# Ordering of the shared PSUM bank pB and of the finish stage, with new marker semaphores, in a fused two-layer graph kernel

A Trainium2 kernel in raw Bass, reviewed for correctness before it was run.

## The reference

~~~python
import numpy as np
import jax
import jax.numpy as jnp
def _softmax(x, axis=-1):
    return jax.nn.softmax(x, axis=axis)
def _gelu(x):
    return jax.nn.gelu(x, approximate=True)
def _silu(x):
    return jax.nn.silu(x)
def _sigmoid(x):
    return jax.nn.sigmoid(x)
def _layernorm(x, axis=-1, eps=1e-5):
    m = jnp.mean(x, axis=axis, keepdims=True)
    v = jnp.var(x, axis=axis, keepdims=True)
    return (x - m) / jnp.sqrt(v + eps)
def _scatter_add(tgt, idx, src, axis=0):
    return tgt.at[idx].add(src)
def _segment_sum(src, seg, n):
    return jax.ops.segment_sum(src, seg, n)
kernel_name = 'mk_adj_resnorm_d2_adj_256_4e2169'
def setup_inputs(seed: int = 0):
    np.random.seed(seed)
    _w = jnp.asarray
    def _rec_inputs():
        import jax
        import jax.numpy as jnp
        _gk = jax.random.key(seed)
        x = -0.0005146 + 1 * jax.random.normal(jax.random.fold_in(_gk, 1), (8, 2048, 256), jnp.float32)
        _a = jax.random.bernoulli(jax.random.fold_in(_gk, 2), 0.0078125, (8, 2048, 2048))
        _a = jnp.logical_or(_a, jnp.swapaxes(_a, -1, -2))
        _a = jnp.logical_or(_a, jnp.eye(2048, dtype=bool))
        adj = _a.astype(jnp.int32)
        return x, adj
    x, adj = _rec_inputs()
    def _L0_gnn_setup():
        import jax, jax.numpy as jnp
        import numpy as np
        B, N, C, OUT, S = (4, 2048, 256, 256, 25)
        DENSITY = 0.008
        key = jax.random.key(seed)
        kA, kX, kW = jax.random.split(key, 3)
        A = jax.random.bernoulli(kA, DENSITY, (B, N, N)).astype(jnp.int32)
        X = jax.random.normal(kX, (B, N, C), dtype=jnp.float32)
        W = jax.random.normal(kW, (2 * C, OUT), dtype=jnp.float32) * np.float32(1.0 / np.sqrt(2 * C))
        b = jnp.zeros((OUT,), dtype=jnp.float32)
        return {'A': A, 'X': X, 'W': W, 'b': b}
    _L0_gnn_all = _L0_gnn_setup()
    _L0_gnn_in = {k: v for k, v in _L0_gnn_all.items() if k in ('W', 'b', )}
    del _L0_gnn_all
    def _L1_gnn_setup():
        import jax, jax.numpy as jnp
        import numpy as np
        B, N, D = (8, 1024, 256)
        H, HO = (4, 64)
        T = 5
        NEG = -1000000000.0
        EPS = 1e-06
        key = jax.random.key(seed)
        ks = jax.random.split(key, 6)
        nodes_embed = jax.random.normal(ks[0], (B, N, D), dtype=jnp.float32)
        node_adj = jax.random.randint(ks[1], (B, N, N), 0, T + 1)
        W = jax.random.normal(ks[2], (H, D, HO), dtype=jnp.float32) * (1.0 / np.sqrt(D))
        a_src = jax.random.normal(ks[3], (H, T, HO), dtype=jnp.float32) * 0.1
        a_dst = jax.random.normal(ks[4], (H, T, HO), dtype=jnp.float32) * 0.1
        bias = jnp.zeros((H, HO), dtype=jnp.float32)
        ln_gamma = jnp.ones((H, HO), dtype=jnp.float32)
        ln_beta = jnp.zeros((H, HO), dtype=jnp.float32)
        return {'nodes_embed': nodes_embed, 'node_adj': node_adj, 'W': W, 'a_src': a_src, 'a_dst': a_dst, 'bias': bias, 'ln_gamma': ln_gamma, 'ln_beta': ln_beta}
    _L1_gnn_all = _L1_gnn_setup()
    _L1_gnn_in = {k: v for k, v in _L1_gnn_all.items() if k in ('W', 'a_src', 'a_dst', 'bias', 'ln_gamma', 'ln_beta', )}
    del _L1_gnn_all
    return {
        "x": x,
        "adj": adj,
        "L0_gnn_W": _L0_gnn_in["W"],
        "L0_gnn_b": _L0_gnn_in["b"],
        "L1_gnn_W": _L1_gnn_in["W"],
        "L1_gnn_a_src": _L1_gnn_in["a_src"],
        "L1_gnn_a_dst": _L1_gnn_in["a_dst"],
        "L1_gnn_bias": _L1_gnn_in["bias"],
        "L1_gnn_ln_gamma": _L1_gnn_in["ln_gamma"],
        "L1_gnn_ln_beta": _L1_gnn_in["ln_beta"],
    }
def reference(x, adj, L0_gnn_W, L0_gnn_b, L1_gnn_W, L1_gnn_a_src, L1_gnn_a_dst, L1_gnn_bias, L1_gnn_ln_gamma, L1_gnn_ln_beta):
    import jax
    import jax.numpy as jnp
    def _L0_gnn_ref(A, X, W, b):
        import jax, jax.numpy as jnp
        import numpy as np
        B, N, C, OUT, S = (4, 2048, 256, 256, 25)
        DENSITY = 0.008
        mask = A != 0
        neg_inf = jnp.float32(-jnp.inf)
        pri = -jnp.arange(N, dtype=jnp.float32)
        scores = jnp.where(mask, pri, neg_inf)
        vals, idx = jax.lax.top_k(scores, S)
        valid = vals > neg_inf
        feats = jax.vmap(lambda x, i: x[i])(X, idx)
        feats = jnp.where(valid[..., None], feats, neg_inf)
        agg = feats.max(axis=2)
        degree = mask.sum(axis=-1)
        agg = jnp.where((degree <= S)[..., None], jnp.maximum(agg, 0.0), agg)
        h = jnp.concatenate([X, agg], axis=-1)
        out = jax.nn.relu(jnp.einsum('bnf,fo->bno', h, W) + b)
        return out
    def _L1_gnn_ref(nodes_embed, node_adj, W, a_src, a_dst, bias, ln_gamma, ln_beta):
        import jax, jax.numpy as jnp
        import numpy as np
        B, N, D = (8, 1024, 256)
        H, HO = (4, 64)
        T = 5
        NEG = -1000000000.0
        EPS = 1e-06
        h = jnp.einsum('bnd,hde->bhne', nodes_embed, W)
        e_src = jnp.einsum('bhne,hte->bhtn', h, a_src)
        e_dst = jnp.einsum('bhne,hte->bhtn', h, a_dst)
        n_types = a_src.shape[1]
        weight = jnp.zeros(h.shape[:2] + (h.shape[2], h.shape[2]), dtype=h.dtype)
        for t in range(n_types):
            mask = (node_adj == t + 1).astype(h.dtype)[:, None]
            weight = weight + mask * (e_src[:, :, t, :, None] + e_dst[:, :, t, None, :])
        weight = jax.nn.leaky_relu(weight, negative_slope=0.01)
        weight = jnp.where(node_adj[:, None] == 0, NEG, weight)
        attention = jax.nn.softmax(weight, axis=-1)
        dst = jnp.einsum('bhij,bhje->bhie', attention, h) + bias[None, :, None, :]
        out = jax.nn.relu(dst) + h
        mu = out.mean(axis=-1, keepdims=True)
        var = out.var(axis=-1, keepdims=True)
        out = (out - mu) / jnp.sqrt(var + EPS) * ln_gamma[None, :, None, :] + ln_beta[None, :, None, :]
        b, hh, n, e = out.shape
        return out.transpose(0, 2, 1, 3).reshape(b, n, hh * e)
    x = _layernorm(x + _L0_gnn_ref(adj, x, L0_gnn_W, L0_gnn_b), axis=-1)
    x = _layernorm(x + _L1_gnn_ref(x, adj, L1_gnn_W, L1_gnn_a_src, L1_gnn_a_dst, L1_gnn_bias, L1_gnn_ln_gamma, L1_gnn_ln_beta), axis=-1)
    return x
_drawn_inputs = setup_inputs
def setup_inputs(seed=0):
    import zlib
    import numpy as np
    out = dict(_drawn_inputs(seed))
    spreads = {'L0_gnn_b': (0.0, 0.1),
     'L1_gnn_bias': (0.0, 0.1),
     'L1_gnn_ln_gamma': (1.0, 0.2),
     'L1_gnn_ln_beta': (0.0, 0.1)}
    factors = {'L1_gnn_a_src': 3.118}
    for name, (base, spread) in spreads.items():
        noise = np.random.default_rng([zlib.crc32(name.encode()), seed]).standard_normal(out[name].shape)
        drawn = base * np.exp(spread * noise) if base else spread * noise
        out[name] = jnp.asarray(drawn.astype(out[name].dtype))
    for name, factor in factors.items():
        out[name] = (out[name] * factor).astype(out[name].dtype)
    return out
~~~

## The kernel before

This version failed with a data race:

~~~text
PsumBankConflict: PSUM bank conflict (core 0): PE WRITE(pB) and the earlier DVE READ(pB) both use PSUM bank 7, partitions 0-31, and nothing orders them: the earlier instruction is DVE instruction #148 and engine PE is only synchronized with DVE instructions through #146. Two engines may not access one 2048-byte PSUM bank within the same 32-partition quadrant at the same time, reads included and whether or not their bytes overlap (here partitions 0-127 on DVE and 0-127 on PE): the bank is one single-ported RAM per partition and the hardware does not arbitrate. On trn2 the NEFF runs to completion and NRT reports TRAINIUM_NC_ERROR_TYPE_PSUM_COLLISION (NRT_EXEC_COMPLETED_WITH_ERR, code 1004), a colliding read can return corrupted data and a colliding Activation or DVE write is mostly dropped; measured for every pairing of a PE write, an Activation read or write and a DVE read or write in one block, clean across quadrants and across banks. Order the two with a semaphore wait, or put them on different banks. (neuron-cc's scheduler fences such pairs, in a pass concourse does not run; Tile serializes the accesses to each PSUM bank.)
Prior Instruction I-5508 : DVE TensorTensor wait:S[s_topk]>=1 out=[dt.float32@key_a_set:[[128, 128], [1, 128]]] in=[dt.float32@pB_set+384:[[512, 128], [1, 128]], dt.float32@key_b_set:[[128, 128], [1, 128]]] op=AluOpType.add  update:S[s_topk]++1
[cut]
~~~

~~~python
from contextlib import ExitStack
import concourse.bass as bass
from concourse import mybir
ALU = mybir.AluOpType
ACT = mybir.ActivationFunctionType
AX = mybir.AxisListType
F32 = mybir.dt.float32
F16 = mybir.dt.float16
BF16 = mybir.dt.bfloat16
I32 = mybir.dt.int32
U32 = mybir.dt.uint32
U8 = mybir.dt.uint8
P = 128
B, N, C = 8, 2048, 256
HEADS, HO = 4, 64
HW = HO + 1
S = 25
JT = N // P
TILES = B * JT
QT = 4
IB = QT * P
QUADS = TILES // QT
BQ = JT // QT
RING = 6
WORD = 16
WORDS = N // WORD
WPT = P // WORD
NIB = 4
TOP = 32
CH = 5
CR = S // CH
HALF = JT // 2
UNITS = JT * 2
UVB = 4
BIG = 3.0e38
FIN = QT * (BQ + 1)
CHUNK_AFTER = [0, 2, 4, 5, 7]
LN0_EPS = 1e-5
HEAD_EPS = 1e-6
LEAK = 0.01
class Quad:
    def __init__(self, eng, q, first, last):
        self.eng, self.q, self.first, self.last = eng, q, first, last
    def on(self, u, lag):
        here = [0 <= QT * q + u - lag < TILES for q in (self.first, self.last)]
        assert here[0] == here[1]
        return here[0]
    def wait(self, sem, count):
        if count(self.last) <= 0:
            return
        assert count(self.first) > 0
        self.eng.wait_ge(sem, count(self.q))
def run_quads(eng, step):
    def quad(q, first, last):
        for u in range(QT):
            step(Quad(eng, q, first, last), u)
    for a, b in ((0, 1), (1, BQ), (BQ, BQ + 1), (BQ + 1, BQ + 2), (BQ + 2, QUADS - 1), (QUADS - 1, QUADS),
                 (QUADS, QUADS + 1), (QUADS + 1, QUADS + BQ), (QUADS + BQ, QUADS + BQ + 1),
                 (QUADS + BQ + 1, QUADS + BQ + 2)):
        if b == a + 1:
            quad(a, a, a)
        else:
            with eng.Fori(a, b) as q:
                quad(q, a, b - 1)
def projected(quad, u):
    return QT * quad.q + u - 1 if QT * quad.first + u <= TILES + 1 else TILES
def after(quad, u, ahead):
    return quad.q + (u + ahead) // QT, (u + ahead) % QT
class Chain:
    def __init__(self, eng, sem):
        self.eng, self.sem, self.n = eng, sem, 0
    def then(self, instruction):
        self.n += 1
        instruction.then_inc(self.sem, 1)
        self.eng.wait_ge(self.sem, self.n)
    def end(self):
        self.eng.sem_clear(self.sem)
def layers_program(nc, x, adj, w0, b0, w1, a_src, a_dst, bias1, gamma, beta,
                   c_id16, c_id32, c_pack, c_wordkey, c_nib, c_mask, c_col, c_sel, c_base, out):
    x_rows = x.rearrange("b n c -> (b n) c")
    adj_rows = adj.rearrange("b n m -> (b n) m")
    out_rows = out.rearrange("b n c -> (b n) c")
    x1_dram = nc.dram_tensor("x1_dram", (B * N, C), F32).ap()
    ctx = ExitStack()
    with ctx:
        def sb(name, shape, dt):
            return ctx.enter_context(nc.sbuf_tensor(name, shape, dt))
        def ps(name, shape, dt):
            return ctx.enter_context(nc.psum_tensor(name, shape, dt))
        def sem(name):
            return ctx.enter_context(nc.semaphore(name))
        id16 = sb("id16", [P, P], F16)
        id32 = sb("id32", [P, P], F32)
        pack = sb("pack", [P, WPT], BF16)
        wordkey = sb("wordkey", [P, WORDS], F32)
        nibkey = sb("nibkey", [P, NIB], F32)
        bitmask = sb("bitmask", [P, NIB], I32)
        colkey = sb("colkey", [P, NIB], F32)
        sel = sb("sel", [HEADS, HEADS, P], F32)
        w0_sb = sb("w0_sb", [P, 4, C], F32)
        b0_sb = sb("b0_sb", [1, C], F32)
        ones_row = sb("ones_row", [1, P], F32)
        wcat = sb("wcat", [P, 2, C + 2 * HEADS], F32)
        bias_b = sb("bias_b", [P, C], F32)
        gamma_b = sb("gamma_b", [P, C], F32)
        beta_b = sb("beta_b", [P, C], F32)
        eps0 = sb("eps0", [P, 1], F32)
        eps1 = sb("eps1", [P, 1], F32)
        rowbase = sb("rowbase", [P, TILES], F32)
        adj_sb = sb("adj_sb", [P, N], I32)
        mask_sb = sb("mask_sb", [P, N], F16)
        stage = sb("stage", [P, JT, P], BF16)
        maskT = sb("maskT", [P, RING * JT, IB], U8)
        key_a = sb("key_a", [P, WORDS], F32)
        key_b = sb("key_b", [P, WORDS], F32)
        top = sb("top", [P, TOP], F32)
        topi = sb("topi", [P, TOP], I32)
        part = sb("part", [P, TOP, NIB], I32)
        high = sb("high", [P, TOP], I32)
        value = sb("value", [P, TOP, NIB], F32)
        pad = sb("pad", [P, S], F32)
        lim = [sb(f"lim{p}", [P, 2], F32) for p in range(2)]
        idx = [sb(f"idx{p}", [P, S], U32) for p in range(2)]
        rows = sb("rows", [P, CH, CR * C], F32)
        cmax = sb("cmax", [P, CH, C], F32)
        agg = sb("agg", [P, C], F32)
        xt = [sb(f"xt{p}", [P, C], F32) for p in range(2)]
        xaT = sb("xaT", [P, 4, P], F32)
        r0 = sb("r0", [P, C], F32)
        st0 = sb("st0", [P, 6], F32)
        mv0 = sb("mv0", [P, 2], F32)
        sd0 = sb("sd0", [P, 1], F32)
        rs0 = sb("rs0", [P, 1], F32)
        x1 = [sb(f"x1_{p}", [P, C], F32) for p in range(2)]
        x1T = sb("x1T", [P, 2, P], F32)
        hs = sb("hs", [P, 2 * JT, HEADS, HW], F32)
        esT = sb("esT", [HEADS, RING * IB], F32)
        bj = sb("bj", [P, 2 * JT, HEADS], F32)
        dj = sb("dj", [P, 2 * JT, HEADS], F32)
        ndj = sb("ndj", [P, 2 * JT, HEADS], F32)
        rb = sb("rb", [P, HEADS, IB], F32)
        uv = [sb(f"uv{k}", [P, 2, IB], F32) for k in range(UVB)]
        rden = sb("rden", [P, QT, HEADS], F32)
        dst = sb("dst", [P, QT, C], F32)
        x1r = [sb(f"x1r{p}", [P, C], F32) for p in range(2)]
        oh = sb("oh", [P, C], F32)
        sth = sb("sth", [P, HEADS, 6], F32)
        mvh = sb("mvh", [P, HEADS, 2], F32)
        sdh = sb("sdh", [P, HEADS], F32)
        rsh = sb("rsh", [P, HEADS], F32)
        stf = sb("stf", [P, 6], F32)
        mvf = sb("mvf", [P, 2], F32)
        r1 = sb("r1", [P, 1], F32)
        sdf = sb("sdf", [P, 1], F32)
        rsf = sb("rsf", [P, 1], F32)
        outb = [sb(f"outb{p}", [P, C], F32) for p in range(2)]
        acc = [ps(f"acc{i}", [P, 512], F32) for i in range(QT)]
        pT = [ps(f"pT{i}", [P, HALF * P], F16) for i in range(2)]
        pA = ps("pA", [P, 512], F32)
        pB = ps("pB", [P, 512], F32)
        p_lin, p_key = pB[:, 0:C], pB[:, 384:384 + WORDS]
        p_h = pB[:, 0:C + 2 * HEADS]
        p_x1T, p_es = pA[:, 0:2 * P], pA[0:HEADS, 2 * P:3 * P]
        s_const = sem("s_const")
        s_start = sem("s_start")
        s_setup = sem("s_setup")
        s_wa = sem("s_wa")
        s_adj = sem("s_adj")
        s_x = [sem(f"s_xin{p}") for p in range(2)]
        s_mask = sem("s_mask")
        s_T = sem("s_T")
        s_stage = sem("s_stage")
        s_ring = sem("s_ring")
        s_key = sem("s_key")
        s_keyread = sem("s_keyread")
        s_topk = sem("s_topk")
        s_idx = sem("s_idx")
        s_rows = [sem(f"s_rows{c}") for c in range(CH)]
        s_rfree = sem("s_rfree")
        s_maxc = sem("s_maxc")
        s_agg = sem("s_agg")
        s_xaT = sem("s_xaT")
        s_xaE = sem("s_xaE")
        s_lin = sem("s_lin")
        s_r0 = sem("s_r0")
        s_late = sem("s_late")
        s_mv0 = sem("s_mv0")
        s_sd0 = sem("s_sd0")
        s_x1 = sem("s_x1")
        s_x1st = [sem(f"s_x1store{p}") for p in range(2)]
        s_x1T = sem("s_x1T")
        s_x1E = sem("s_x1E")
        s_h = sem("s_h")
        s_proj = sem("s_proj")
        s_ed = sem("s_ed")
        s_es = sem("s_es")
        s_rb = sem("s_rb")
        s_v = sem("s_v")
        s_u = sem("s_u")
        s_pe = sem("s_pe")
        s_blk = sem("s_blk")
        s_accfree = sem("s_accfree")
        s_norm = sem("s_norm")
        s_x1r = [sem(f"s_x1load{p}") for p in range(2)]
        s_fin = sem("s_fin")
        s_mvh = sem("s_mvh")
        s_sdh = sem("s_sdh")
        s_mvf = sem("s_mvf")
        s_sdf = sem("s_sdf")
        s_out = sem("s_out")
        s_st = [sem(f"s_st{p}") for p in range(2)]
        consts = [(id16[:], c_id16), (id32[:], c_id32), (pack[:], c_pack), (wordkey[:], c_wordkey),
                  (nibkey[:], c_nib), (bitmask[:], c_mask), (colkey[:], c_col), (sel[:], c_sel),
                  (w0_sb[:], w0.rearrange("(c p) o -> p c o", p=P)),
                  (b0_sb[:], b0.rearrange("(a n) -> a n", a=1)),
                  (bias_b[:], bias1.rearrange("h e -> (h e)").partition_broadcast(P)),
                  (gamma_b[:], gamma.rearrange("h e -> (h e)").partition_broadcast(P)),
                  (beta_b[:], beta.rearrange("h e -> (h e)").partition_broadcast(P)),
                  (rowbase[:], c_base),
                  (dst[:, 0, :].rearrange("p (h e) -> p h e", h=HEADS), a_src[:, 0, :].partition_broadcast(P)),
                  (dst[:, 1, :].rearrange("p (h e) -> p h e", h=HEADS), a_dst[:, 0, :].partition_broadcast(P)),
                  (wcat[:, 0, 0:C].rearrange("p (h e) -> p h e", h=HEADS), w1.rearrange("h (c p) e -> p c h e", p=P)[:, 0]),
                  (wcat[:, 1, 0:C].rearrange("p (h e) -> p h e", h=HEADS), w1.rearrange("h (c p) e -> p c h e", p=P)[:, 1])]
        CONST = 16 * len(consts)
        block = ctx.enter_context(nc.Block())
        @block.sync
        def _(sp):
            for dst_ap, src in consts:
                sp.dma_start(dst_ap, src).then_inc(s_const, 16)
            sp.dma_start(adj_sb[:], adj_rows[0:P, :]).then_inc(s_adj, 16)
            def step(quad, u):
                s, p = QT * quad.q + u, u % 2
                if quad.on(u, -1):
                    quad.wait(s_mask, lambda q: QT * q + u + 1)
                    sp.dma_start(adj_sb[:], adj_rows[bass.ds((s + 1) * P, P), :]).then_inc(s_adj, 16)
                if quad.on(u, 0):
                    quad.wait(s_r0, lambda q: QT * q + u - 1)
                    sp.dma_start(xt[p][:], x_rows[bass.ds(s * P, P), :]).then_inc(s_x[p], 16)
                if quad.on(u, 2):
                    quad.wait(s_x1, lambda q: QT * q + u - 1)
                    sp.dma_start(x1_dram[bass.ds((s - 2) * P, P), :], x1[p][:]).then_inc(s_x1st[p], 16)
                if quad.on(u, FIN):
                    quad.wait(s_out, lambda q: QT * q + u - FIN - 1)
                    quad.wait(s_x1st[p], lambda q: 16 * (2 * q + (u - FIN) // 2 + 1))
                    sp.dma_start(x1r[p][:], x1_dram[bass.ds((s - FIN) * P, P), :]).then_inc(s_x1r[p], 16)
                if quad.on(u, FIN + 1):
                    quad.wait(s_out, lambda q: QT * q + u - FIN)
                    sp.dma_start(out_rows[bass.ds((s - FIN - 1) * P, P), :], outb[1 - p][:]).then_inc(s_st[1 - p], 16)
            run_quads(sp, step)
            for p in range(2):
                sp.wait_ge(s_st[p], 16 * TILES // 2)
                sp.wait_ge(s_x1st[p], 16 * TILES // 2)
        @block.gpsimd
        def _(pool):
            def step(quad, u):
                if not quad.on(u, 0):
                    return
                p = u % 2
                quad.wait(s_idx, lambda q: QT * q + u + 1)
                for c in range(CH):
                    quad.wait(s_rfree, lambda q: CH * (QT * q + u) + c + 1)
                    pool.wait_ge(s_start, 1)
                    for r in range(CR):
                        k = c * CR + r
                        nc.gpsimd.indirect_dma_start(
                            rows[:, c, r * C:(r + 1) * C], None, x_rows,
                            bass.IndirectOffsetOnAxis(ap=idx[p][:, k:k + 1], axis=0)).then_inc(s_rows[c], 16)
            run_quads(pool, step)
        @block.scalar
        def _(act):
            act.wait_ge(s_const, CONST)
            act.wait_ge(s_setup, 1)
            def transposed(quad, u, g_of):
                qg, ug = after(quad, u, g_of)
                for hf in range(2):
                    quad.wait(s_T, lambda q: 2 * (QT * q + u + g_of) + hf + 1)
                    quad.wait(s_key, lambda q: QT * q + u + g_of)
                    src = pT[hf][:, :].rearrange("p (j i) -> p j i", i=P)
                    nc.scalar.activation(stage[:, hf * HALF:(hf + 1) * HALF, :], src, ACT.Copy).then_inc(s_stage, 1)
                    quad.wait(s_blk, lambda q: q + (u + g_of) // QT + 1)
                    nc.scalar.activation(maskT[:, bass.ds(qg % RING * JT + hf * HALF, HALF), ug * P:(ug + 1) * P],
                                         src, ACT.Copy).then_inc(s_ring, 1)
            def relu_units(quad, u, part):
                par = (quad.q - BQ) // BQ % 2 * JT
                for n in range(part * 4, part * 4 + 4):
                    jt, hh, k = QT * u + n // 2, n % 2, n % UVB
                    quad.wait(s_pe, lambda q: UNITS * (q - BQ) + 8 * u + n - UVB + 1)
                    for i in range(2):
                        h = 2 * hh + i
                        last = nc.scalar.activation(uv[k][:, i, :], rb[:, h, :], ACT.Relu,
                                                    bias=ndj[:, bass.ds(par + jt, 1), h], scale=bj[:, bass.ds(par + jt, 1), h])
                    last.then_inc(s_v, 1)
            def step(quad, u):
                s, p = QT * quad.q + u, u % 2
                if quad.on(u, -1):
                    transposed(quad, u, 1)
                att = quad.on(u, QT * BQ)
                if att and u == 0:
                    for h in range(HEADS):
                        quad.wait(s_es, lambda q: HEADS * (q - BQ) + h + 1)
                        nc.scalar.activation(rb[:, h, :], pA[:, :], ACT.Exp, scale=1.0 - LEAK).then_inc(s_rb, 1)
                    act.wait_ge(s_rb, HEADS * (quad.q - BQ + 1))
                if quad.on(u, 1):
                    quad.wait(s_xaT, lambda q: QT * q + u)
                    quad.wait(s_lin, lambda q: QT * q + u - 1)
                    nc.scalar.activation(xaT[:, :, :], pA[:, :].rearrange("p (c i) -> p c i", c=4), ACT.Copy).then_inc(s_xaE, 1)
                if att:
                    act.wait_ge(s_proj, projected(quad, u))
                    relu_units(quad, u, 0)
                if quad.on(u, 1):
                    quad.wait(s_mv0, lambda q: QT * q + u)
                    nc.scalar.activation(sd0[:], mv0[:, 1:2], ACT.Sqrt, bias=eps0[:]).then_inc(s_sd0, 1)
                if att:
                    relu_units(quad, u, 1)
                if quad.on(u, 1):
                    project(quad, u)
                if quad.on(u, FIN):
                    quad.wait(s_mvh, lambda q: QT * q + u - FIN + 1)
                    nc.scalar.activation(sdh[:, :], mvh[:, :, 1], ACT.Sqrt, bias=eps1[:]).then_inc(s_sdh, 1)
                    quad.wait(s_mvf, lambda q: QT * q + u - FIN + 1)
                    nc.scalar.activation(sdf[:], mvf[:, 1:2], ACT.Sqrt, bias=eps0[:]).then_inc(s_sdf, 1)
            def project(quad, u):
                qg, ug = after(quad, u, -1)
                quad.wait(s_x1T, lambda q: QT * q + u)
                nc.scalar.activation(x1T[:, :, :], p_x1T.rearrange("p (c i) -> p c i", c=2), ACT.Copy).then_inc(s_x1E, 1)
                quad.wait(s_h, lambda q: QT * q + u)
                quad.wait(s_pe, lambda q: UNITS * (q + (u - 1) // QT - BQ))
                t = qg // BQ % 2 * JT + qg % BQ * QT + ug
                hcopy = nc.scalar.activation(hs[:, bass.ds(t, 1), :, 0:HO],
                                             pB[:, 0:C].rearrange("p (t h e) -> p t h e", t=1, h=HEADS), ACT.Copy)
                hcopy.then_inc(s_ed, 1)
                nc.scalar.activation(esT[:, bass.ds(qg % RING * IB + ug * P, P)], p_es, ACT.Copy).then_inc(s_ed, 1)
                ed = pB[:, C + HEADS:C + 2 * HEADS]
                nc.scalar.activation(bj[:, bass.ds(t, 1), :], ed.unsqueeze(1), ACT.Exp).then_inc(s_ed, 1)
                nc.scalar.activation(dj[:, bass.ds(t, 1), :], ed.unsqueeze(1), ACT.Exp, scale=LEAK).then_inc(s_ed, 1)
                quad.wait(s_ed, lambda q: 4 * (QT * q + u))
                nc.scalar.activation(ndj[:, bass.ds(t, 1), :], dj[:, bass.ds(t, 1), :], ACT.Copy, scale=-1.0).then_inc(s_proj, 1)
            quad0 = Quad(act, 0, 0, 0)
            transposed(quad0, 0, 0)
            run_quads(act, step)
        @block.vector
        def _(dve):
            for t in range(2 * JT):
                nc.vector.memset(hs[:, t, :, HO:HW], 1.0)
            nc.vector.memset(ones_row[:], 1.0)
            nc.vector.memset(eps0[:], LN0_EPS)
            nc.vector.memset(eps1[:], HEAD_EPS).then_inc(s_rfree, CH)
            dve.wait_ge(s_const, CONST)
            for c in range(2):
                for k in range(2):
                    nc.vector.tensor_tensor(r0[:], wcat[:, c, 0:C], dst[:, k, :], ALU.mult).then_inc(s_wa, 1)
                    dve.wait_ge(s_wa, 4 * c + 2 * k + 1)
                    nc.vector.tensor_reduce(wcat[:, c, C + HEADS * k:C + HEADS * (k + 1)],
                                            r0[:].rearrange("p (h e) -> p h e", h=HEADS), axis=AX.X, op=ALU.add).then_inc(s_wa, 1)
                    dve.wait_ge(s_wa, 4 * c + 2 * k + 2)
            nc.vector.memset(r0[:, 0:1], 0.0).then_inc(s_blk, RING)
            nc.vector.memset(r0[:, 2:3], 0.0).then_inc(s_start, 1)
            nc.vector.memset(r0[:, 1:2], 0.0).then_inc(s_setup, 1)
            def top32(ch):
                a, b = key_a, key_b
                for k in range(0, TOP, 8):
                    ch.then(nc.vector.max(top[:, k:k + 8], a[:]))
                    if k + 8 < TOP:
                        ch.then(nc.vector.match_replace(b[:], top[:, k:k + 8], a[:], 0.0))
                        a, b = b, a
            def early(quad, u, g_of):
                p = (u + g_of) % 2
                g = QT * quad.q + u + g_of
                quad.wait(s_adj, lambda q: 16 * (QT * q + u + g_of + 1))
                quad.wait(s_T, lambda q: 2 * (QT * q + u + g_of))
                nc.vector.tensor_scalar(mask_sb[:], adj_sb[:], 0.0, None, ALU.not_equal).then_inc(s_mask, 1)
                quad.wait(s_key, lambda q: QT * q + u + g_of + 1)
                ch = Chain(dve, s_topk)
                ch.then(nc.vector.scalar_tensor_tensor(key_b[:], p_key, 0.0, wordkey[:], ALU.is_gt, ALU.mult))
                ch.then(nc.vector.tensor_tensor(key_a[:], p_key, key_b[:], ALU.add))
                nc.vector.memset(pad[:, 0:1], 0.0).then_inc(s_keyread, 1)
                top32(ch)
                ch.then(nc.vector.tensor_copy(topi[:], top[:]))
                nc.vector.tensor_scalar(high[:], topi[:], 10, (WORDS - 1) << 6, ALU.logical_shift_right, ALU.bitwise_and)
                for n in range(NIB):
                    last = nc.vector.tensor_scalar(part[:, :, n], topi[:], WORD - NIB * (n + 1), 15,
                                                   ALU.logical_shift_right, ALU.bitwise_and)
                ch.then(last)
                a3, b3 = (k[:].rearrange("p (t n) -> p t n", n=NIB) for k in (key_a, key_b))
                ch.then(nc.vector.tensor_tensor(value[:], high[:].unsqueeze(2).to_broadcast([P, TOP, NIB]),
                                                nibkey[:].unsqueeze(1).to_broadcast([P, TOP, NIB]), ALU.add))
                ch.then(nc.vector.scalar_tensor_tensor(b3, part[:], 0.0, value[:], ALU.is_gt, ALU.mult))
                ch.then(nc.vector.tensor_tensor(a3, part[:], b3, ALU.add))
                top32(ch)
                ch.then(nc.vector.tensor_copy(topi[:], top[:]))
                nc.vector.tensor_scalar(high[:], topi[:], 2, N - NIB, ALU.logical_shift_right, ALU.bitwise_and)
                ch.then(nc.vector.tensor_tensor(part[:], topi[:].unsqueeze(2).to_broadcast([P, TOP, NIB]),
                                                bitmask[:].unsqueeze(1).to_broadcast([P, TOP, NIB]), ALU.bitwise_and))
                ch.then(nc.vector.tensor_tensor(value[:], high[:].unsqueeze(2).to_broadcast([P, TOP, NIB]),
                                                colkey[:].unsqueeze(1).to_broadcast([P, TOP, NIB]), ALU.add))
                ch.then(nc.vector.scalar_tensor_tensor(a3, part[:], 0.0, value[:], ALU.is_gt, ALU.mult))
                top32(ch)
                nc.vector.tensor_scalar(lim[p][:, 0:1], top[:, S:S + 1], 0.0, -BIG, ALU.is_gt, ALU.mult)
                nc.vector.tensor_scalar(lim[p][:, 1:2], top[:, 0:1], 0.0, BIG, ALU.is_gt, ALU.mult)
                ch.then(nc.vector.tensor_scalar(pad[:], top[:, 0:S], 0.0, top[:, 0:1], ALU.is_equal, ALU.mult))
                ch.then(nc.vector.tensor_tensor(pad[:], pad[:], top[:, 0:S], ALU.add))
                ch.then(nc.vector.tensor_scalar(pad[:], pad[:], 1.0, -1.0, ALU.max, ALU.mult))
                ch.then(nc.vector.tensor_scalar(idx[p][:], pad[:], rowbase[:, bass.ds(g, 1)], None, ALU.add))
                nc.vector.memset(pad[:, 0:1], 0.0).then_inc(s_idx, 1)
                ch.end()
            def late(quad, u):
                p = (u - 1) % 2
                quad.wait(s_lin, lambda q: QT * q + u)
                nc.vector.scalar_tensor_tensor(r0[:], p_lin, 0.0, xt[p][:], ALU.max, ALU.add).then_inc(s_r0, 1)
                quad.wait(s_r0, lambda q: QT * q + u)
                ch = Chain(dve, s_late)
                ch.then(nc.vector.bn_stats(st0[:], r0[:]))
                ch.then(nc.vector.bn_aggr(mv0[:], st0[:]))
                nc.vector.memset(r1[:], 0.0).then_inc(s_mv0, 1)
                quad.wait(s_sd0, lambda q: QT * q + u)
                ch.then(nc.vector.reciprocal(rs0[:], sd0[:]))
                ch.end()
                quad.wait(s_x1st[p], lambda q: 16 * (2 * q + (u - 1) // 2))
                quad.wait(s_x1T, lambda q: QT * q + u - 2)
                nc.vector.tensor_scalar(x1[p][:], r0[:], mv0[:, 0:1], rs0[:], ALU.subtract, ALU.mult).then_inc(s_x1, 1)
            def masked(quad, u, n):
                par = (quad.q - BQ) // BQ % 2 * JT
                jt, hh, k = QT * u + n // 2, n % 2, n % UVB
                quad.wait(s_v, lambda q: UNITS * (q - BQ) + 8 * u + n + 1)
                m = maskT[:, bass.ds((quad.q - BQ) % RING * JT + jt, 1), :].rearrange("p a i -> p (a i)")
                for i in range(2):
                    last = nc.vector.scalar_tensor_tensor(uv[k][:, i, :], uv[k][:, i, :],
                                                          dj[:, bass.ds(par + jt, 1), 2 * hh + i], m, ALU.add, ALU.mult)
                last.then_inc(s_u, 1)
                if u == QT - 1 and n == 7:
                    nc.vector.memset(r1[:], 0.0).then_inc(s_blk, 1)
            def maximum(quad, u, c):
                quad.wait(s_rows[c], lambda q: 16 * CR * (QT * q + u + 1))
                nc.vector.tensor_reduce(cmax[:, c, :], rows[:, c, :].rearrange("p (r f) -> p f r", f=C),
                                        axis=AX.X, op=ALU.max).then_inc(s_rfree, 1)
            def aggregate(quad, u):
                quad.wait(s_rfree, lambda q: CH * (QT * q + u + 2))
                quad.wait(s_xaT, lambda q: QT * q + u)
                ch = Chain(dve, s_maxc)
                ch.then(nc.vector.tensor_reduce(agg[:], cmax[:].rearrange("p c f -> p f c"), axis=AX.X, op=ALU.max))
                nc.vector.tensor_scalar(agg[:], agg[:], lim[u % 2][:, 0:1], lim[u % 2][:, 1:2], ALU.max, ALU.min).then_inc(s_agg, 1)
                ch.end()
            def norm(quad):
                quad.wait(s_pe, lambda q: UNITS * (q - BQ))
                ch = Chain(dve, s_norm)
                for i in range(QT):
                    sums = acc[i][:, 0:HEADS * HW].rearrange("p (h e) -> p h e", h=HEADS)
                    last = nc.vector.reciprocal(rden[:, i, :], sums[:, :, HO])
                ch.then(last)
                for i in range(QT):
                    sums = acc[i][:, 0:HEADS * HW].rearrange("p (h e) -> p h e", h=HEADS)
                    last = nc.vector.tensor_tensor(dst[:, i, :].rearrange("p (h e) -> p h e", h=HEADS), sums[:, :, 0:HO],
                                                   rden[:, i, :].unsqueeze(2).to_broadcast([P, HEADS, HO]), ALU.mult)
                ch.then(last)
                ch.end()
                nc.vector.memset(r1[:], 0.0).then_inc(s_accfree, 1)
            def finish(quad, u):
                p = u % 2
                m = quad.q - BQ - 1
                t = m // BQ % 2 * JT + m % BQ * QT + u
                ch = Chain(dve, s_fin)
                oh3 = oh[:].rearrange("p (h e) -> p h e", h=HEADS)
                def per_head(a):
                    return a.unsqueeze(2).to_broadcast([P, HEADS, HO])
                ch.then(nc.vector.tensor_tensor(oh[:], dst[:, u, :], bias_b[:], ALU.add))
                ch.then(nc.vector.scalar_tensor_tensor(oh3, oh3, 0.0, hs[:, bass.ds(t, 1), :, 0:HO].rearrange("p a h e -> p (a h) e"),
                                                       ALU.max, ALU.add))
                for h in range(HEADS):
                    last = nc.vector.bn_stats(sth[:, h, :], oh3[:, h, :])
                ch.then(last)
                for h in range(HEADS):
                    last = nc.vector.bn_aggr(mvh[:, h, :], sth[:, h, :])
                ch.then(last)
                nc.vector.memset(r1[:], 0.0).then_inc(s_mvh, 1)
                ch.then(nc.vector.tensor_tensor(oh3, oh3, per_head(mvh[:, :, 0]), ALU.subtract))
                quad.wait(s_sdh, lambda q: QT * q + u - FIN + 1)
                ch.then(nc.vector.reciprocal(rsh[:], sdh[:]))
                ch.then(nc.vector.tensor_tensor(oh3, oh3, per_head(rsh[:]), ALU.mult))
                ch.then(nc.vector.tensor_tensor(oh[:], oh[:], gamma_b[:], ALU.mult))
                ch.then(nc.vector.tensor_tensor(oh[:], oh[:], beta_b[:], ALU.add))
                quad.wait(s_x1r[p], lambda q: 16 * (2 * q + (u - FIN) // 2 + 1))
                ch.then(nc.vector.tensor_tensor(oh[:], oh[:], x1r[p][:], ALU.add))
                ch.then(nc.vector.bn_stats(stf[:], oh[:]))
                ch.then(nc.vector.bn_aggr(mvf[:], stf[:]))
                nc.vector.memset(r1[:], 0.0).then_inc(s_mvf, 1)
                quad.wait(s_sdf, lambda q: QT * q + u - FIN + 1)
                ch.then(nc.vector.reciprocal(rsf[:], sdf[:]))
                quad.wait(s_st[p], lambda q: 16 * (2 * q + (u - FIN) // 2))
                nc.vector.tensor_scalar(outb[p][:], oh[:], mvf[:, 0:1], rsf[:], ALU.subtract, ALU.mult).then_inc(s_out, 1)
                ch.end()
            def step(quad, u):
                if u == 0 and quad.on(u, FIN):
                    norm(quad)
                if quad.on(u, -1):
                    early(quad, u, 1)
                if quad.on(u, 1):
                    late(quad, u)
                att, gather = quad.on(u, QT * BQ), quad.on(u, 0)
                if att:
                    dve.wait_ge(s_proj, projected(quad, u))
                for n in range(8):
                    if att:
                        masked(quad, u, n)
                    if gather and n in CHUNK_AFTER:
                        maximum(quad, u, CHUNK_AFTER.index(n))
                if gather:
                    aggregate(quad, u)
                if quad.on(u, FIN):
                    finish(quad, u)
            early(Quad(dve, 0, 0, 0), 0, 0)
            run_quads(dve, step)
        @block.tensor
        def _(pe):
            pe.wait_ge(s_const, CONST)
            pe.wait_ge(s_setup, 1)
            def transpose_mask(quad, u, g_of):
                quad.wait(s_mask, lambda q: QT * q + u + g_of + 1)
                for hf in range(2):
                    quad.wait(s_ring, lambda q: 2 * (QT * q + u + g_of - 1) + hf + 1)
                    for j in range(HALF):
                        jt = hf * HALF + j
                        last = nc.tensor.transpose(pT[hf][:, j * P:(j + 1) * P], mask_sb[:, jt * P:(jt + 1) * P], id16[:])
                    last.then_inc(s_T, 1)
                quad.wait(s_stage, lambda q: 2 * (QT * q + u + g_of + 1))
                quad.wait(s_keyread, lambda q: QT * q + u + g_of)
                for jt in range(JT):
                    last = nc.tensor.matmul(p_key[:, jt * WPT:(jt + 1) * WPT], stage[:, jt, :], pack[:], start=True, stop=True)
                last.then_inc(s_key, 1)
            def spread(quad):
                for h in range(HEADS):
                    if h == 0:
                        pe.wait_ge(s_proj, projected(quad, 0))
                    else:
                        quad.wait(s_rb, lambda q: HEADS * (q - BQ) + h)
                    pe.wait_ge(s_start, 1)
                    nc.tensor.matmul(pA[:, :], sel[:, h, :], esT[:, bass.ds((quad.q - BQ) % RING * IB, IB)],
                                     start=True, stop=True).then_inc(s_es, 1)
            def product0(quad, u):
                p = (u - 1) % 2
                quad.wait(s_agg, lambda q: QT * q + u)
                quad.wait(s_x[p], lambda q: 16 * (2 * q + (u - 1) // 2 + 1))
                quad.wait(s_proj, lambda q: QT * q + u - 1)
                if u == 0 and quad.on(u, QT * BQ):
                    quad.wait(s_rb, lambda q: HEADS * (q - BQ + 1))
                for c in range(4):
                    src = (xt[p] if c < 2 else agg)[:, c % 2 * P:(c % 2 + 1) * P]
                    last = nc.tensor.transpose(pA[:, c * P:(c + 1) * P], src, id32[:])
                last.then_inc(s_xaT, 1)
                quad.wait(s_xaE, lambda q: QT * q + u)
                for c in range(4):
                    nc.tensor.matmul(p_lin, xaT[:, c, :], w0_sb[:, c, :], start=(c == 0), stop=False)
                nc.tensor.matmul(p_lin, ones_row[:], b0_sb[:], start=False, stop=True).then_inc(s_lin, 1)
            def product1(quad, u):
                p = (u - 1) % 2
                quad.wait(s_x1, lambda q: QT * q + u)
                for c in range(2):
                    last = nc.tensor.transpose(p_x1T[:, c * P:(c + 1) * P], x1[p][:, c * P:(c + 1) * P], id32[:])
                last.then_inc(s_x1T, 1)
                quad.wait(s_x1E, lambda q: QT * q + u)
                for c in range(2):
                    nc.tensor.matmul(p_h, x1T[:, c, :], wcat[:, c, :], start=(c == 0), stop=(c == 1))
                for c in range(2):
                    last = nc.tensor.matmul(p_es, wcat[:, c, C:C + HEADS], x1T[:, c, :], start=(c == 0), stop=(c == 1))
                last.then_inc(s_h, 1)
            def attend(quad, u, part):
                par = (quad.q - BQ) // BQ % 2 * JT
                for n in range(4 * part, 4 * part + 4):
                    jt, hh, k = QT * u + n // 2, n % 2, n % UVB
                    quad.wait(s_u, lambda q: UNITS * (q - BQ) + 8 * u + n + 1)
                    for i in range(2):
                        h = 2 * hh + i
                        for it in range(QT):
                            last = nc.tensor.matmul(acc[it][:, h * HW:(h + 1) * HW], uv[k][:, i, it * P:(it + 1) * P],
                                                    hs[:, bass.ds(par + jt, 1), h, :].rearrange("p a e -> p (a e)"),
                                                    start=(jt == 0 and h == 0), stop=(jt == JT - 1 and h == HEADS - 1),
                                                    skip_group_check=True)
                    last.then_inc(s_pe, 1)
            def step(quad, u):
                att = quad.on(u, QT * BQ)
                if quad.on(u, -1):
                    transpose_mask(quad, u, 1)
                if att and u == 0:
                    spread(quad)
                if quad.on(u, 1):
                    product0(quad, u)
                if att:
                    if u == 0:
                        quad.wait(s_accfree, lambda q: q - BQ)
                    pe.wait_ge(s_proj, projected(quad, u))
                    attend(quad, u, 0)
                    attend(quad, u, 1)
                if quad.on(u, 1):
                    product1(quad, u)
            transpose_mask(Quad(pe, 0, 0, 0), 0, 0)
            run_quads(pe, step)
def constants():
    import numpy as np
    j = np.arange(P)
    pack = np.zeros((P, WPT), np.float32)
    pack[j, j // WORD] = 2.0 ** (WORD - 1 - j % WORD)
    sel = np.zeros((HEADS, HEADS, P), np.float32)
    for h in range(HEADS):
        sel[h, h, :] = 1.0
    rows = lambda v, dt: np.tile(np.asarray(v, dt)[None, :], (P, 1))
    return {
        "id16": (np.eye(P, dtype=np.float16), F16),
        "id32": (np.eye(P, dtype=np.float32), F32),
        "pack": (pack, BF16),
        "wordkey": (rows((WORDS - 1 - np.arange(WORDS)) * 2.0 ** WORD, np.float32), F32),
        "nibkey": (rows(16.0 * (NIB - 1 - np.arange(NIB)), np.float32), F32),
        "bitmask": (rows(2 ** (NIB - 1 - np.arange(NIB)), np.int32), I32),
        "colkey": (rows(4.0 - np.arange(NIB), np.float32), F32),
        "sel": (sel, F32),
        "rowbase": (rows((np.arange(TILES) // JT + 1) * float(N), np.float32), F32),
    }
_INS = ['x', 'adj', 'L0_gnn_W', 'L0_gnn_b', 'L1_gnn_W', 'L1_gnn_a_src', 'L1_gnn_a_dst', 'L1_gnn_bias',
        'L1_gnn_ln_gamma', 'L1_gnn_ln_beta']
_OUTS = [((B, N, C), 'float32')]
def kernel(**inputs):
    import ml_dtypes
    import numpy as _np
    import concourse.bacc as _bacc
    from concourse import mybir as _mybir
    from concourse.bass_utils import run_bass_kernel_spmd as _run
    nc = _bacc.Bacc("TRN2", target_bir_lowering=False, num_devices=1)
    arrays, args = {}, []
    for name in _INS:
        a = _np.ascontiguousarray(inputs[name])
        arrays[f"in_{name}_dram"] = a
        args.append(nc.dram_tensor(f"in_{name}_dram", a.shape, _mybir.dt.from_np(a.dtype), kind="ExternalInput").ap())
    for name, (a, dt) in constants().items():
        if dt == BF16:
            a = a.astype(ml_dtypes.bfloat16)
        arrays[f"const_{name}_dram"] = a
        args.append(nc.dram_tensor(f"const_{name}_dram", a.shape, dt, kind="ExternalInput").ap())
    for i, (shape, dtype) in enumerate(_OUTS):
        dt = _mybir.dt.from_np(_np.dtype(dtype))
        args.append(nc.dram_tensor(f"out_{i}_dram", shape, dt, kind="ExternalOutput").ap())
    layers_program(nc, *args)
    r = _run(nc, [arrays], core_ids=[0])
    return r.results[0]["out_0_dram"]
~~~

## The change

The kernel runs a max-aggregation graph layer and a four-head graph-attention layer over 128 row tiles, as a hand-synchronised five-engine pipeline with peeled register loops. This version orders every user of the PSUM bank that holds `p_key`, `p_lin` and `p_h`. The key matmuls now wait for the last projection's ACT reads, and the layer-0 matmuls wait for the VectorE key read of the tile ahead. It also makes each `finish` wait for the previous tile's output before it reuses `oh`, and it replaces the `s_start` waits with `sem_inc` markers on Pool and PE.

~~~diff
--- before.py
+++ after.py
@@ -161,9 +161,10 @@
         p_lin, p_key = pB[:, 0:C], pB[:, 384:384 + WORDS]
         p_h = pB[:, 0:C + 2 * HEADS]
         p_x1T, p_es = pA[:, 0:2 * P], pA[0:HEADS, 2 * P:3 * P]
         s_const = sem("s_const")
-        s_start = sem("s_start")
+        s_go_pool = sem("s_go_pool")
+        s_go_pe = sem("s_go_pe")
         s_setup = sem("s_setup")
         s_wa = sem("s_wa")
         s_adj = sem("s_adj")
         s_x = [sem(f"s_xin{p}") for p in range(2)]
@@ -258,9 +259,9 @@
                 p = u % 2
                 quad.wait(s_idx, lambda q: QT * q + u + 1)
                 for c in range(CH):
                     quad.wait(s_rfree, lambda q: CH * (QT * q + u) + c + 1)
-                    pool.wait_ge(s_start, 1)
+                    pool.sem_inc(s_go_pool, 1)
                     for r in range(CR):
                         k = c * CR + r
                         nc.gpsimd.indirect_dma_start(
                             rows[:, c, r * C:(r + 1) * C], None, x_rows,
@@ -353,9 +354,8 @@
                     nc.vector.tensor_reduce(wcat[:, c, C + HEADS * k:C + HEADS * (k + 1)],
                                             r0[:].rearrange("p (h e) -> p h e", h=HEADS), axis=AX.X, op=ALU.add).then_inc(s_wa, 1)
                     dve.wait_ge(s_wa, 4 * c + 2 * k + 2)
             nc.vector.memset(r0[:, 0:1], 0.0).then_inc(s_blk, RING)
-            nc.vector.memset(r0[:, 2:3], 0.0).then_inc(s_start, 1)
             nc.vector.memset(r0[:, 1:2], 0.0).then_inc(s_setup, 1)
             def top32(ch):
                 a, b = key_a, key_b
                 for k in range(0, TOP, 8):
@@ -458,8 +458,9 @@
                 p = u % 2
                 m = quad.q - BQ - 1
                 t = m // BQ % 2 * JT + m % BQ * QT + u
                 ch = Chain(dve, s_fin)
+                quad.wait(s_out, lambda q: QT * q + u - FIN)
                 oh3 = oh[:].rearrange("p (h e) -> p h e", h=HEADS)
                 def per_head(a):
                     return a.unsqueeze(2).to_broadcast([P, HEADS, HO])
                 ch.then(nc.vector.tensor_tensor(oh[:], dst[:, u, :], bias_b[:], ALU.add))
@@ -522,8 +523,9 @@
                         last = nc.tensor.transpose(pT[hf][:, j * P:(j + 1) * P], mask_sb[:, jt * P:(jt + 1) * P], id16[:])
                     last.then_inc(s_T, 1)
                 quad.wait(s_stage, lambda q: 2 * (QT * q + u + g_of + 1))
                 quad.wait(s_keyread, lambda q: QT * q + u + g_of)
+                quad.wait(s_proj, lambda q: QT * q + u + g_of - 2)
                 for jt in range(JT):
                     last = nc.tensor.matmul(p_key[:, jt * WPT:(jt + 1) * WPT], stage[:, jt, :], pack[:], start=True, stop=True)
                 last.then_inc(s_key, 1)
             def spread(quad):
@@ -531,9 +533,9 @@
                     if h == 0:
                         pe.wait_ge(s_proj, projected(quad, 0))
                     else:
                         quad.wait(s_rb, lambda q: HEADS * (q - BQ) + h)
-                    pe.wait_ge(s_start, 1)
+                    pe.sem_inc(s_go_pe, 1)
                     nc.tensor.matmul(pA[:, :], sel[:, h, :], esT[:, bass.ds((quad.q - BQ) % RING * IB, IB)],
                                      start=True, stop=True).then_inc(s_es, 1)
             def product0(quad, u):
                 p = (u - 1) % 2
@@ -541,8 +543,10 @@
                 quad.wait(s_x[p], lambda q: 16 * (2 * q + (u - 1) // 2 + 1))
                 quad.wait(s_proj, lambda q: QT * q + u - 1)
                 if u == 0 and quad.on(u, QT * BQ):
                     quad.wait(s_rb, lambda q: HEADS * (q - BQ + 1))
+                if quad.on(u, -1):
+                    quad.wait(s_keyread, lambda q: QT * q + u + 2)
                 for c in range(4):
                     src = (xt[p] if c < 2 else agg)[:, c % 2 * P:(c % 2 + 1) * P]
                     last = nc.tensor.transpose(pA[:, c * P:(c + 1) * P], src, id32[:])
                 last.then_inc(s_xaT, 1)
~~~

## The check

The check is the build for the chip, then a run in the instruction-level simulator with its race detector on. The run must end, and the outputs must be finite and agree with the reference within bounds. The ways it can end:

A. it passes
B. a data race: two accesses to the same memory (SBUF, PSUM or DRAM) that nothing orders, a PSUM bank conflict among them
C. a semaphore race: a wait that different increments can meet, or an increment or clear that is not ordered with a wait and can change what the wait sees
D. deadlock or hang: instructions wait on each other for ever, whether the build finds the cycle, the simulator stops, or the run times out
E. NaN or inf turns up in an output or on the way
F. wrong values: finite, but they differ from the reference by more than the check allows
G. a read of memory that was never written or still holds another tile's data, or an access out of bounds
H. the build refuses the kernel: no space, an operand or instruction that the hardware rules do not allow, or a check of the builder such as low-precision accumulation
I. the chip stops the program with an error

## The review, before the run

Let s = 4q+u. At step s, PE runs key(s+1), spread, product0(s-1), attend and product1(s-1). DVE runs early(s+1), late(s-1), masked/maximum, aggregate(s) and finish(s-20).

**pB (`p_key`, `p_lin`, `p_h`), the bank that failed.**
- The key write for tile s+1 follows key read s through `s_keyread >= s+1`. It follows late(s-2)'s `p_lin` read through product1's earlier `s_x1 >= s-1`. It follows ACT's `hcopy`/`ed` reads for tile s-2 through the new `s_proj >= s-1`; `s_proj` is raised only after `s_ed` reaches 4 per tile.
- The `p_lin` write for tile s-1 follows key read s+1 through the new `s_keyread >= s+2`. That is the reported pair. The `s_keyread` memset sits behind the chain wait on `key_a`, so it marks a finished read.
- At s=127 and s=128, `quad.on(u, -1)` is false. Step 126 already waited for 128, which is the last key read.
- The `p_h` write follows `s_x1 >= s`, hence late's read.
- ACT and DVE reads of this bank are kept apart through PE: key(s+2) needs project(s-1), and `s_h` lies behind the key read.

**Deadlock from the new waits.** Key read s+1 needs PE's mask transposes and key matmuls plus ACT's `stage` copy, all ahead of product0(s-1) in their own streams. DVE's early precedes late, so it needs nothing from product0 of that step. `s_proj >= s-1` comes from ACT's project in step s-1, which precedes the `stage` copy PE already awaits. ACT's Sqrt sits after relu units 0-3, whose own waits ask only for the previous step's `s_pe`. No cycle.

**Wait assertions.** The `s_proj` count is -1, 0, 1 for q=0, u=0..2 in a peeled quad, and 3 at q=1. The `s_out` count is 0 at q=5, u=0 and is skipped; it is at least 4 in the loop from q=6. The new `s_keyread` counts are always positive.

**Other banks.**
- pA: spread h=0 waits `s_proj`, later heads wait `s_rb`, product0 waits for both, and product1 follows `s_xaE`. From q=33 on, the last Exp read is ordered through `s_v`, `s_u` and PE.
- pT: guarded by `s_ring`.
- acc: guarded by `s_pe` and `s_accfree`. One start per bank at jt=0, h=0; the other heads overwrite cleared bits.

**Marker semaphores.** `s_go_pool` rises 640 times and `s_go_pe` 128 times, and nobody waits on them. The preceding register waits still hold their in-order streams. Removing the `s_start` memset drops no ordering: ACT and PE keep `s_setup`, and Pool keeps `s_idx` and `s_rfree`.

**SBUF reuse.**
- `oh`/`mvf`: `s_out >= s-20` covers the previous finish, including the tail where no early chain intervenes.
- `rows`: five initial credits, then one per maximum.
- `idx`/`lim`: overwritten only after maximum/aggregate of the same parity.
- `maskT`: six slots; `s_blk >= qg+1` is available two quads earlier.
- `uv`: `s_pe >= U-3` for four buffers.
- `hs`: the opposite batch parity is written, and finish reads slots 12-15 while slots 0-2 are refilled.
- `x1_dram`: each load waits for the matching store count.
- DMA semaphores: reused for a later tile only after the completions of the tile before on that semaphore were consumed.

**Numerics.** Word keys stay below 2^23, so they are exact. Nibble and column keys decode to 2048-col. Padding repeats the first neighbour, and `lim` reproduces the degree<=25 rule. Exp is factored as max(e^(.99es)·e^(ed), e^(.01ed)), and the dropped factor cancels in the division. Self-loops keep denominators positive. Adjacency is 0/1, so only edge type 0 matters.

**Least trust.** The pB sequence deserves the least trust, since three engines share one bank and the earlier run stopped within the first few tiles. The rest of the pipeline is therefore backed only by this trace. A smaller doubt is whether the builder accepts a bare `sem_inc` carrying a register wait.

A 0.66, B 0.13, C 0.03, D 0.04, E 0.01, F 0.06, G 0.01, H 0.05, I 0.01

Forecast: A.

## The result

The version passed the check.

## Why

The one run shown with parts left out is the version before, and its message can be placed by counting. DVE issues 46 instructions in setup: 32 memsets of `hs`, three more memsets, eight `wcat` steps and three marker memsets. `early` is 46 instructions, so `early` for tile 0 ends at #92. Step s=0 adds `early` for tile 1, five `maximum` reductions and two instructions of `aggregate`, and ends at #145. If waits and clears are not numbered, #146 is the write of `mask_sb` for tile 2 and #148 is the second read of `p_key` for tile 2. These match the message, including its `TensorTensor` into `key_a`.

PE in step 1 had waited for that mask through `s_mask`. Nothing later in DVE's stream held it back before it wrote `p_lin` in `product0`. The other PE writes of this bank were already held: key matmuls by `s_keyread`, and `p_h` by `quad.wait(s_x1, lambda q: QT * q + u)`, since `late` follows `early`. The PE side of the message is not printed in full, so `p_lin` is found by elimination.

**The closing line.** `product0` now has `quad.wait(s_keyread, lambda q: QT * q + u + 2)`. At s=1 the count is 3, reached by the marker of tile 2. That marker comes after `ch.then(nc.vector.tensor_tensor(key_a[:], p_key, key_b[:], ALU.add))`, which waits for its own increment, so both bank reads are over.

Small slips here would show (not run):
- `+ 1` would ask for 2, which tile 1 already gave, and leave the reported pair open.
- `+ 3` would deadlock. In PE's code, `product0` of step s stands before `transpose_mask` of step s+1; the former would wait for a key read that needs the latter's matmuls.
- Without `if quad.on(u, -1)`, step 127 would ask for 129, and only 128 markers exist. With it, step 126 has already waited for 128.

**Key matmuls against ACT's reads.** `quad.wait(s_proj, lambda q: QT * q + u + g_of - 2)` asks for s-1, which includes the projection of tile s-2. `s_proj` rises only after `s_ed` reaches four per tile, so `hcopy` and both `ed` reads are finished. The `stage` copy already awaited by PE stands after that projection in ACT's stream, so this wait may add no new order.

**The finish stage.** `quad.wait(s_out, lambda q: QT * q + u - FIN)` makes each tile wait for the last read of `oh`, `mvf` and `rsf` by the tile before. At s=20 the count is 0 and no wait is emitted.

**Markers.** `s_go_pool` rises 128 × 5 = 640 times and `s_go_pe` 32 × 4 = 128 times. No instruction waits on either, so they cannot satisfy or spoil a wait. Removing `s_start` takes away no needed order: PE keeps `s_setup`, and Pool keeps `s_idx` and `s_rfree`.

The pass shows that the simulator found no conflict left in this version, that the build accepts the markers, and that the values agree. It does not settle which additions besides the `s_keyread` wait were needed, nor what the markers contribute, since no run leaves just one of them out. The earlier run stopped too soon to show whether its later stages were sound.

## On a chip

The Trainium skill's PSUM page says that the hardware does not arbitrate two engines on one bank and quadrant, so on a chip the result rests on the same semaphore order that the simulator accepted. Its ScalarE page measures `Exp` up to 165 ULP off on inputs in [1, 2), and how near the outputs come to the bounds with the chip's tables is not shown. No chip run and no timing are shown.

## The review in hindsight

The forecast was right. The deciding step was to match the reported pair with the new wait: "The `p_lin` write for tile s-1 follows key read s+1 through the new `s_keyread >= s+2`", together with the check that the marker stands behind the chain's wait. It also checked the end of the range, where the guard drops the wait at s=127 and s=128, and traced the new waits for a cycle.

One place was looser than it could have been. "the earlier run stopped within the first few tiles" was left uncounted, although DVE's instruction numbers place the failure in step 1 at tile 2's key read, which would have confirmed that the named pair was the reported one. The doubt about a bare `sem_inc` was fair, since nothing printed before the result closed it; the passing build did.

## What to carry to other kernels

When several values share one PSUM bank, list every reader and writer of the bank, not of each column range: the run before failed on disjoint columns, and the Trainium skill's PSUM page says that collisions go by bank and quadrant. For a wait added in a skewed pipeline, work out the count at the first step, one steady step and the last, and compare it with the total number of increments. Use the instruction numbers in a race report to find the exact trip before judging whether a change closes it.
